# A change to a kernel

A Trainium2 kernel in raw Bass. Each change is traced through the code before it is run; then its result is given, and at the end why.

## The inputs

From the reference program:

~~~python
kernel_name = 'mk_metaformer_d1_conv_nchw384_0df0a3'
~~~

The reference program's inputs, by name, type and shape:

~~~text
x: float32 [8, 384, 32, 32]
L0_conv_qkv_w: float32 [384, 1152]
L0_conv_qkv_b: float32 [1152]
L0_conv_proj_w: float32 [384, 384]
L0_conv_proj_b: float32 [384]
L0_conv_mlp_w1: float32 [2, 192]
L0_conv_mlp_b1: float32 [192]
L0_conv_mlp_w2: float32 [192, 8]
L0_conv_mlp_b2: float32 [8]
L0_ffn_W1: float32 [1536, 384]
L0_ffn_b1: float32 [1536]
L0_ffn_W2: float32 [384, 1536]
L0_ffn_b2: float32 [384]
~~~

## The kernel

This version passes the check below. Parts that the changes do not touch are left out, as marked.

~~~python
from contextlib import ExitStack
import concourse.bass as bass
from concourse import mybir
F32 = mybir.dt.float32
F16 = mybir.dt.float16
BF16 = mybir.dt.bfloat16
I32 = mybir.dt.int32
ALU = mybir.AluOpType
ACT = mybir.ActivationFunctionType
AX_X = mybir.AxisListType.X
ABSMAX = bass.bass_isa.ReduceOp.absmax
P = 128
B, C, HT, WD = 8, 384, 32, 32
N = HT * WD
KC = C // P
HEADS = 8
D = C // HEADS
PAIRS = HEADS // 2
NT = N // P
RT = P // WD
HALF = 512
MLP = max(32, C // 2)
MH = MLP // 2
FF = 4 * C
# ... lines 25 to 29 left out
G1, G2 = FF // GROUPS, C // GROUPS
WS = 16.0
SCALE = D ** -0.5 / (WS * WS)
CS = 2048.0
NR, ND, NDP = HT + NT * RT - RT, 2 * HT - 1, 2 * HT
Z = 6
RING = 3
MX_AT = [0, 3, 3, 3, 3, 3, 1, 0]
QK_ORDER = [0, 3, 1, 4, 2, 5]
PREPARE = {(0, 2): ("mean",), (0, 4): ("var",), (0, 6): ("rstd",),
           (1, 2): ("qk", 0), (1, 4): ("qk", 3), (2, 2): ("qk", 1),
           (2, 4): ("qk", 4), (3, 2): ("qk", 2), (3, 4): ("qk", 5)}
def image_steps(prepare):
    out = []
    for p in range(PAIRS):
        maxima = iter([("m", p + 1, hh, i) for hh in range(2) for i in range(NT)] if p + 1 < PAIRS else [])
        for j in range(NT):
            out += [("s", p, hh, j) for hh in range(2)]
            mx = [next(maxima) for _ in range(MX_AT[j])] if p + 1 < PAIRS else []
            last = (p, j - 1) if j else (p - 1, NT - 1)
            pv = [("pv", *last, f) for f in range(2)] if last[0] >= 0 else []
            for n in range(3):
                out += pv[n:n + 1] + mx[n:n + 1]
            if p > 0 and j < 3:
                out += [[("sums", p - 1), ("ot", p - 1), ("rb", p - 1)][j]]
            if p + 1 < PAIRS and j == NT - 2:
                out += [("ct", p + 1)]
            if (p, j) in PREPARE and (prepare or PREPARE[p, j] in LN_TILES):
                out += [PREPARE[p, j]]
    q = PAIRS - 1
    mx = FIRST_MAX if prepare else []
    v = [[t] if prepare else [] for t in V_TILES]
    out += mx[0:3] + [("pv", q, NT - 1, f) for f in range(2)] + [("sums", q)] + v[0] + mx[3:6] + [("ot", q)]
    out += v[1] + mx[6:9] + v[2] + mx[9:12] + [("rb", q)] + v[3] + mx[12:16]
    out += [("proj", 0)] + ([("ct", PAIRS)] if prepare else []) + [("proj", m) for m in range(1, KC)]
    return out
FIRST_MAX = [("m", PAIRS, hh, i) for hh in range(2) for i in range(NT)]
# ... lines 67 to 73 stand in the diff
    return [t for t in image_steps(prepare) if t[0] not in ("pv", "sums")]
class Round:
    def __init__(self, names, before, times=1, own=()):
        self.uses, self.place = [0] * len(before), {}
        k = 0
        for name in names:
            slot = RING if name in own else k % RING
            k += name not in own
            self.place[name] = (slot, before[slot] + self.uses[slot])
            self.uses[slot] += 1
        self.after = [a + times * u for a, u in zip(before, self.uses)]
        self.n = 0
    def at(self, n):
        self.n = n
        return self
    def count(self, tile):
        slot, c = self.place[tile]
        return slot, (c if isinstance(self.n, int) else self.n * self.uses[slot] + c)
def tile_waits(bufs, ready, free):
    def taken(eng, tile, r):
        slot, c = r.count(tile)
        eng.wait_ge(free[slot], c + 1)
        return bufs[slot], ready[slot]
    def filled(eng, tile, r):
# ... lines 98 to 100 left out
    def read(eng, tile, r, into=None):
        slot, c = r.count(tile)
        if into is None or r.place[into][0] != slot:
            eng.wait_ge(free[slot], c + 2)
    return taken, filled, read
def metaformer(nc, x, qkv_w, qkv_b, proj_w, proj_b, mlp_w1, mlp_b1, mlp_w2, mlp_b2, W1, b1, W2, b2, out):
    x_v = x.rearrange("b (k p) h w -> b p k (h w)", p=P)
    out_v = out.rearrange("b (k p) h w -> b p k (h w)", p=P)
    tab = nc.dram_tensor("tab", (HEADS, ND * NDP), F32, kind="Internal").ap()
    tabr = nc.dram_tensor("tabr", (HEADS, ND * NDP), BF16, kind="Internal").ap()
    win = nc.dram_tensor("win", (WD, HEADS, ND, WD), F32, kind="Internal").ap()
    winr = nc.dram_tensor("winr", (WD, HEADS, ND, WD), BF16, kind="Internal").ap()
    qk_d = nc.dram_tensor("qk_d", (B, 2, 2 * C, N), F16, kind="Internal").ap()
    with ExitStack() as top:
# ... lines 115 to 118 left out
        xn = sbuf(top, "xn", [P, 2, KC, N], F16)
        L = {
            "xc": sbuf(top, "xc", [P, KC, N]),
            "xn": xn,
            "sq": xn[:, :, :, :].rearrange("p s k n -> p (s k n)").bitcast(F32).rearrange("p (k n) -> p k n", n=N),
            "std": sbuf(top, "std", [P, NT]),
            "rstd": sbuf(top, "rstd", [P, NT]),
            "eps": sbuf(top, "eps", [P, 2]),
        }
        ring = [top.enter_context(nc.psum_tensor(f"ring{i}", [P, 2 * HALF], F32)) for i in range(RING)]
        acc = top.enter_context(nc.psum_tensor("acc", [P, 2 * HALF], F32))
        with ExitStack() as att:
            T = {
                "bias": sbuf(att, "bias", [P, HEADS, NR * WD]),
                "wh": sbuf(att, "wh", [P, KC, 3 * C], F16),
                "wl": sbuf(att, "wl", [P, KC, 3 * C], F16),
                "wp": sbuf(att, "wp", [P, PAIRS, C]),
# ... lines 136 to 138 left out
            with ExitStack() as ctx:
                setup_attention(nc, ctx, sbuf, T, L, ident, mean_w, ring, acc, x_v, qkv_w, qkv_b, proj_w, proj_b,
                                mlp_w1, mlp_b1, mlp_w2, mlp_b2, tab, tabr)
            with ExitStack() as ctx:
                attention(nc, ctx, sbuf, T, L, ident, mean_w, ring, acc, x_v, out_v, tab, tabr, win, winr, qk_d)
        with ExitStack() as ffn:
            T = {
                "w1t": sbuf(ffn, "w1t", [P, KC, FF], F16),
                "w2t": sbuf(ffn, "w2t", [P, FK, C], F16),
                "b1s": sbuf(ffn, "b1s", [P, FK]),
                "b2s": sbuf(ffn, "b2s", [P, KC]),
            }
            with ExitStack() as ctx:
                setup_ffn(nc, ctx, sbuf, T, ident, mean_w, ring, acc, W1, b1, W2, b2)
            with ExitStack() as ctx:
                feed_forward(nc, ctx, sbuf, T, L, ident, mean_w, ring, acc, out_v)
def setup_attention(nc, ctx, sbuf, T, L, ident, mean_w, ring, acc, x_v, qkv_w, qkv_b, proj_w, proj_b,
                    mlp_w1, mlp_b1, mlp_w2, mlp_b2, tab, tabr):
    def sem(name):
        return ctx.enter_context(nc.semaphore(name))
    NG, PTS = 8, ND * NDP
    CH = PTS // NG
    wtmp = sbuf(ctx, "wtmp", [P, KC, 3 * C])
    bv = sbuf(ctx, "bv", [P, PAIRS])
    pb0 = sbuf(ctx, "pb0", [P, KC])
    w1s = sbuf(ctx, "w1s", [2, MLP])
    b1c = sbuf(ctx, "b1c", [MH, 2])
    w2c = sbuf(ctx, "w2c", [MH, 2, HEADS])
    b2c = sbuf(ctx, "b2c", [HEADS, 1])
    gx = sbuf(ctx, "gx", [1, PTS])
    grid = sbuf(ctx, "grid", [2, PTS])
# ... lines 170 to 177 stand in the diff
    S = {n: sem("s_" + n) for n in ("x_in", "xc_ready", "sq_ready", "summed", "rstd_ready", "xn_ready", "xh_ready",
                                    "xl_ready")}
    ready, free = ([None] * RING + [sem(f"s_{n}")] for n in ("ready", "free"))
    taken, filled, read = tile_waits([*ring, acc], ready, free)
    r = Round(LN_TILES, [0] * (RING + 1), 1, set(LN_TILES))
    LN_PE = {0: "mean", 3: "var", 4: "rstd"}
    LN_DVE = {0: "mean", 4: "var", 5: "rstd"}
    LN_ACT = {1: "mean", 4: "var", 6: "rstd"}
    W_AT = 2
    block = ctx.enter_context(nc.Block())
    @block.sync
    def _(sp):
        with nc.allow_non_contiguous_dma(reason="biases by partition"):
            sp.dma_start(w1s[:, :], mlp_w1).then_inc(loads, 16)
            sp.dma_start(b1c[:, :], mlp_b1.rearrange("(a p) -> p a", a=2)).then_inc(loads, 16)
            sp.dma_start(w2c[:, :, :], mlp_w2.rearrange("(a p) n -> p a n", a=2)).then_inc(loads, 16)
# ... lines 194 to 209 stand in the diff
        sp.wait_ge(tab_out, 32)
    @block.gpsimd
    def _(pool):
        nc.gpsimd.iota(grid[:, :], [[1, ND], [0, NDP]], base=-(HT - 1), channel_multiplier=0,
                       allow_small_or_imprecise_dtypes=True).then_inc(gridi, 1)
        nc.gpsimd.iota(gx[:, :], [[0, ND], [1, NDP]], base=-(WD - 1), channel_multiplier=0,
                       allow_small_or_imprecise_dtypes=True).then_inc(gridi, 1)
        nc.gpsimd.memset(T["wp"][:, :, :], 0.0).then_inc(pads, 1)
        nc.gpsimd.memset(bv[:, :], 0.0).then_inc(pads, 1)
        nc.gpsimd.memset(mean_w[:, :], 1.0 / C).then_inc(cst, 1)
        nc.gpsimd.memset(ident[:, :], 0.0).then_inc(cst, 1)
        pool.wait_ge(cst, 2)
        nc.gpsimd.affine_select(out=ident[:, :], in_=ident[:, :], compare_op=ALU.not_equal, fill=1.0, base=0,
                                pattern=[[-1, P]], channel_multiplier=1).then_inc(cst, 1)
        nc.gpsimd.memset(eps[:, 0:1], 1e-6).then_inc(cst, 1)
        nc.gpsimd.memset(eps[:, 1:2], 1e-5).then_inc(cst, 1)
        sum_tiles(nc, pool, 0, S, xc, sq)
        layernorm_pool(nc, pool, 0, S, sq, xc, xn)
    @block.scalar
# ... lines 229 to 235 stand in the diff
                act.wait_ge(tabp, c - 1)
            for a in range(2):
                nc.scalar.activation(hid[:, c % 2, a, :], ring[c % 2][0:MH, a * HALF:a * HALF + CH], ACT.Gelu,
                                     bias=b1c[:, a:a + 1]).then_inc(hidr, 1)
            if c in LN_ACT:
                layernorm_act(nc, act, LN_ACT[c], filled, read, 0, r, S, xc, sq, std, eps[:, 0:1], xn)
            if c == W_AT:
                act.wait_ge(wload, 16)
            if 0 <= c - W_AT < KC:
                k = c - W_AT
                nc.scalar.activation(T["wh"][:, k, :], wtmp[:, k, :], ACT.Copy, scale=WS).then_inc(wh_ready, 1)
    @block.tensor
    def _(pe):
        def first_layer(c):
            if c >= 2:
                pe.wait_ge(hidr, 2 * (c - 1))
            for a in range(2):
                last = nc.tensor.matmul(ring[c % 2][0:MH, a * HALF:a * HALF + CH], w1s[:, a * MH:(a + 1) * MH],
# ... lines 254 to 260 stand in the diff
            if c + 1 < NG:
                first_layer(c + 1)
            pe.wait_ge(hidr, 2 * (c + 1))
            if c >= 2:
                pe.wait_ge(tabf, 2 * (c - 1))
            at = (c % 2) * HALF
            for a in range(2):
                last = nc.tensor.matmul(ring[2][0:HEADS, at:at + CH], w2c[:, a, :], hid[:, c % 2, a, :],
                                        start=a == 0, stop=a == 1)
# ... lines 270 to 275 stand in the diff
                last = nc.tensor.matmul(ring[2][:, m:m + 1], T["wp"][:, p, m * P:(m + 1) * P], bv[:, p:p + 1],
                                        start=p == 0, stop=p == PAIRS - 1)
        last.then_inc(pbp, 1)
    @block.vector
    def _(dve):
# ... lines 281 to 287 stand in the diff
            half = ring[2][0:HEADS, (c % 2) * HALF:(c % 2) * HALF + CH]
            nc.vector.tensor_scalar(tab_s[:, c * CH:(c + 1) * CH], half, b2c[:, 0:1], None, ALU.add).then_inc(tabf, 1)
            whole = tabr_s[:, :]
            turned = bass.AP(whole.tensor, whole.offset + PTS - 1 - c * CH, [list(whole.ap[0]), [-1, CH]])
            nc.vector.tensor_scalar(turned, half, b2c[:, 0:1], 1.0 / SCALE, ALU.add, ALU.mult).then_inc(tabf, 1)
            if c in LN_DVE:
                layernorm_dve(nc, dve, LN_DVE[c], filled, read, 0, r, S, xc, std, rstd, xc)
            if 0 <= c - W_AT < KC:
                k = c - W_AT
                dve.wait_ge(wh_ready, k + 1)
                nc.vector.scalar_tensor_tensor(out=T["wl"][:, k, :], in0=wtmp[:, k, :], scalar=WS,
                                               in1=T["wh"][:, k, :], op0=ALU.mult, op1=ALU.subtract)\
                    .then_inc(wdone, 1)
        dve.wait_ge(pbp, 1)
        nc.vector.tensor_tensor(T["pb"][:, :], ring[2][:, 0:KC], pb0[:, :], ALU.add).then_inc(wdone, 1)
def attention(nc, ctx, sbuf, T, L, ident, mean_w, ring, acc, x_v, out_v, tab, tabr, win, winr, qk_d):
    def sem(name):
        return ctx.enter_context(nc.semaphore(name))
    first = Round(PROLOGUE, [0] * RING)
    body = Round(image_tiles(True), first.after, B - 1)
    final = Round(image_tiles(False), body.after)
    bias, wh, wl, wp, qkb, pb = (T[k] for k in ("bias", "wh", "wl", "wp", "qkb", "pb"))
    xc, xn, sq, std, rstd, eps = (L[k] for k in ("xc", "xn", "sq", "std", "rstd", "eps"))
    st = sbuf(ctx, "st", [P, 2, 2, N], F16)
# ... lines 312 to 317 left out
    v = sbuf(ctx, "v", [P, NT, HEADS, 64])
    zp = sbuf(ctx, "zp", [P, Z, N])
    xo = sbuf(ctx, "xo", [P, PAIRS, N])
    cm = sbuf(ctx, "cm", [P, 2, 2 * NT])
    ct = sbuf(ctx, "ct", [2 * NT, 2, P], F16)
    rc = sbuf(ctx, "rc", [P, NT, 2])
    ready = [sem(f"ready{i}") for i in range(RING)]
    free = [sem(f"free{i}") for i in range(RING)]
    taken, filled, read = tile_waits(ring, ready, free)
    names = ("consts", "x_in", "xc_ready", "sq_ready", "summed", "rstd_ready", "xn_ready", "xh_ready", "xl_ready", "win_out",
             "winr_out", "bias_in", "sh_ready", "res_in", "ur_in", "p_ready", "pv_done", "osb_ready", "stored",
             "step", "image")
    S = {n: sem(n) for n in names}
    st_out = [sem(f"st_out{i}") for i in range(2)]
    qk_in = [sem(f"qk_in{i}") for i in range(2)]
    max_in = [sem(f"max_in{i}") for i in range(2)]
    block = ctx.enter_context(nc.Block())
    QK_IN, NTILE = 16 * 6, PAIRS * NT * 2
    def tab_rows(t, h):
        return bass.AP(t.tensor, t.offset + h * ND * NDP + WD - 1, [[NDP, ND], [-1, WD], [1, WD]])
    def store_block(sp, t, im, r):
        read(sp, ("qk", t), r)
        i = QK_ORDER.index(t) % 2
        for s in range(2):
            sp.dma_start(qk_d[bass.ds(im, 1), s, t * P:(t + 1) * P, :].squeeze(0),
                         st[:, i, s, :]).then_inc(st_out[i], 16)
    def load_pair(sp, p, im):
        i, h = p % 2, 2 * p * D
        for s in range(2):
            rows = slice(s * D, (s + 1) * D)
            q = qk_d[bass.ds(im, 1), s, h:h + 2 * D, :].squeeze(0).rearrange("(h d) n -> d h n", d=D)
            sp.dma_start(q2[rows, i, :, :], q).then_inc(qk_in[i], 16)
            for part, dst in ((0, kh), (1, kl)):
                k = qk_d[bass.ds(im, 1), part, C + h:C + h + 2 * D, :].squeeze(0).rearrange("(h d) n -> d h n", d=D)
                sp.dma_start(dst[rows, i, :, :], k).then_inc(qk_in[i], 16)
    def load_window(sp, p):
        for y in range(RT):
            at = (RT - 1 - y) * WD
            sp.dma_start(ur[y * WD:(y + 1) * WD, :, :],
                         winr.rearrange("c h a w -> c h (a w)")[:, 2 * p:2 * p + 2, at:at + NR * WD])\
                .then_inc(S["ur_in"], 16)
    def max_rows(sp, p, r):
        read(sp, ("ct", p), r)
        for hh in range(2):
            sp.dma_start(q2[2 * D:2 * D + 1, p % 2, hh, :],
                         ct[hh * NT:(hh + 1) * NT, p % 2, :]).then_inc(max_in[p % 2], 16)
    @block.sync
    def _(sp):
        def image(b, r, prepare):
            sp.dma_start(xc[:, :, :], x_v[bass.ds(b + 1, 1)].squeeze(0) if prepare else out_v[0])\
                .then_inc(S["x_in"], 16)
            for kind, *at in image_steps(prepare):
                if kind == "qk":
                    store_block(sp, *at, b + 1, r)
                elif kind == "ct":
                    max_rows(sp, *at, r)
                    if at[0] + 1 < PAIRS or prepare:
                        load_window(sp, (at[0] + 1) % PAIRS)
                elif kind == "proj":
                    m, = at
                    read(sp, ("proj", m), r)
                    sp.dma_start(out_v[bass.ds(b, 1), :, m, :].squeeze(0), res[m]).then_inc(S["stored"], 16)
                elif kind == "s" and at[1:] == [1, NT - 1]:
                    p = at[0]
                    if p + 2 < PAIRS or prepare:
                        filled(sp, ("s", p, 1, NT - 1), r)
                        sp.sem_inc(S["image"], 1)
                        if p + 2 >= PAIRS:
                            for i in range(2):
                                sp.wait_ge(st_out[i], b * (32 * KC) + 32 * KC + (32 if p + 2 == PAIRS else 32 * KC))
                        load_pair(sp, (p + 2) % PAIRS, b + (p + 2) // PAIRS)
                    if p == PAIRS - 1:
                        sp.wait_ge(S["stored"], b * (16 * KC) + 1)
                        sp.sem_inc(S["image"], 1)
                        for m in range(KC):
                            sp.dma_start(res[m], x_v[bass.ds(b, 1), :, m, :].squeeze(0)).then_inc(S["res_in"], 16)
        sp.sem_inc(S["stored"], 1)
# ... lines 395 to 407 stand in the diff
            at = (RT - 1 - y) * WD
            sp.dma_start(bias[y * WD:(y + 1) * WD, :, :],
                         win.rearrange("c h a w -> c h (a w)")[:, :, at:at + NR * WD]).then_inc(S["bias_in"], 16)
        max_rows(sp, PAIRS, first.at(0))
        load_window(sp, 1)
        with sp.Fori(0, B - 1) as b:
            image(b, body.at(b), True)
        image(B - 1, final.at(0), False)
        sp.wait_ge(S["stored"], 16 * KC * B + 1)
    @block.gpsimd
    def _(pool):
        nc.gpsimd.memset(v[:, :, :, :], 1.0).then_inc(S["consts"], 1)
        pool.wait_ge(S["consts"], 1)
        nc.gpsimd.memset(kh[2 * D:P, :, :, :], CS).then_inc(S["consts"], 1)
        with pool.Fori(0, B) as b:
            sum_tiles(nc, pool, b, S, xc, sq)
            layernorm_pool(nc, pool, b, S, sq, xc, xn)
    @block.tensor
    def _(pe):
        def scores(p, hh, j, r):
            buf, done = taken(pe, ("s", p, hh, j), r)
            i = p % 2
            for f in range(2):
                cols = slice(f * HALF, (f + 1) * HALF)
                nc.tensor.matmul(buf[:, cols], kh[0:2 * D + 1, i, hh, j * P:(j + 1) * P],
                                 q2[0:2 * D + 1, i, hh, cols], start=True, stop=False)
                last = nc.tensor.matmul(buf[:, cols], kl[0:2 * D, i, hh, j * P:(j + 1) * P],
                                        q2[0:2 * D, i, hh, cols], start=False, stop=True)
            last.then_inc(done, 1)
        def max_scores(p, hh, i, r):
            buf, done = taken(pe, ("m", p, hh, i), r)
            for f in range(2):
                cols = slice(f * HALF, (f + 1) * HALF)
                last = nc.tensor.matmul(buf[:, cols], q2[0:2 * D, p % 2, hh, i * P:(i + 1) * P],
                                        kh[0:2 * D, p % 2, hh, cols], start=True, stop=True)
            last.then_inc(done, 1)
        def max_transpose(p, r):
            buf, done = taken(pe, ("ct", p), r)
            read(pe, ("m", p, 1, NT - 1), r, ("ct", p))
            nc.tensor.transpose(buf[0:2 * NT, 0:P], cm[:, p % 2, :], ident[:, :]).then_inc(done, 1)
        def values(p, j, f, b):
            k = 2 * NT * p + 2 * j
            if f == 0:
                pe.wait_ge(S["p_ready"], b * NTILE + k + 2)
                if j == 0 and p >= 1:
                    pe.wait_ge(S["osb_ready"], b * PAIRS + p)
            cols = slice(f * HALF, (f + 1) * HALF)
            for hh in range(2):
                last = nc.tensor.matmul(acc[64 * hh:64 * hh + 64, cols], v[:, j, 2 * p + hh, :],
                                        zp[:, (k + hh) % Z, cols], start=j == 0, stop=j == NT - 1)
            if f == 1:
                last.then_inc(S["pv_done"], 2)
        def sums_transpose(p, b, r):
            buf, done = taken(pe, ("ot", p), r)
            pe.wait_ge(S["osb_ready"], b * PAIRS + p + 1)
            for i in range(NT):
                last = nc.tensor.transpose(buf[:, i * P:(i + 1) * P], xo[:, p, i * P:(i + 1) * P], ident[:, :])
            last.then_inc(done, 1)
        def sums_broadcast(p, r):
            buf, done = taken(pe, ("rb", p), r)
            read(pe, ("ot", p), r, ("rb", p))
            for i in range(NT):
# ... lines 470 to 475 left out
        def project_qk(t, r, b=None):
            buf, done = taken(pe, ("qk", t), r)
            if b is not None and t == QK_ORDER[0]:
                pe.wait_ge(S["xl_ready"], b * KC + KC)
            for f in range(2):
                cols = slice(f * HALF, (f + 1) * HALF)
                for n, (w, s, k) in enumerate(terms):
                    last = nc.tensor.matmul(buf[:, cols], w[:, k, t * P:(t + 1) * P], xn[:, s, k, cols],
                                            start=n == 0, stop=n == len(terms) - 1)
            last.then_inc(done, 1)
        def project_v(t, r):
            buf, done = taken(pe, ("v", t), r)
            for f in range(2):
                rows = slice((2 * t + f) * P, (2 * t + f + 1) * P)
                for n, (w, s, k) in enumerate(terms):
                    last = nc.tensor.matmul(buf[:, f * HALF:f * HALF + C], xn[:, s, k, rows], w[:, k, 2 * C:3 * C],
                                            start=n == 0, stop=n == len(terms) - 1)
            last.then_inc(done, 1)
        def project_out(m, r):
            buf, done = taken(pe, ("proj", m), r)
            if m == 0:
                read(pe, ("rb", PAIRS - 1), r, ("proj", 0))
            for f in range(2):
                cols = slice(f * HALF, (f + 1) * HALF)
                for p in range(PAIRS):
                    last = nc.tensor.matmul(buf[:, cols], wp[:, p, m * P:(m + 1) * P], xo[:, p, cols],
                                            start=p == 0, stop=p == PAIRS - 1)
            last.then_inc(done, 1)
        def image(b, r, prepare):
            for kind, *at in image_steps(prepare):
                if kind == "s":
                    p, hh, j = at
                    if (hh, j) == (0, 0):
                        pe.wait_ge(max_in[p % 2], b * 64 + 32 * (p // 2 + 1))
                    scores(p, hh, j, r)
                elif kind == "m":
                    p, hh, i = at
                    if (hh, i) == (0, 0):
                        pe.wait_ge(qk_in[p % 2], b * (2 * QK_IN) + QK_IN * (p // 2 + 1))
                    max_scores(p, hh, i, r)
                elif kind == "ct":
                    max_transpose(*at, r)
                elif kind == "pv":
                    values(*at, b)
                elif kind == "ot":
                    sums_transpose(*at, b, r)
                elif kind == "rb":
                    sums_broadcast(*at, r)
                elif kind == "qk":
                    project_qk(*at, r, b)
                elif kind == "v":
                    project_v(*at, r)
                elif kind == "proj":
                    project_out(*at, r)
# ... lines 530 to 544 stand in the diff
        image(B - 1, final.at(0), False)
    @block.scalar
    def _(act):
        def exps(p, hh, j, r):
            k = 2 * NT * p + 2 * j + hh
            read(act, ("s", p, hh, j), r)
            nc.scalar.activation(zp[:, k % Z, :], zp[:, k % Z, :], ACT.Exp).then_inc(S["p_ready"], 1)
        def max_evac(p, r):
            buf, done = filled(act, ("ct", p), r)
            nc.scalar.activation(ct[:, p % 2, :], buf[0:2 * NT, 0:P], ACT.Copy, scale=-1.0 / CS).then_inc(done, 1)
        def qk_high(t, im, r):
            buf, _ = filled(act, ("qk", t), r)
            n = QK_ORDER.index(t)
            if n >= 2:
                act.wait_ge(st_out[n % 2], im * (32 * KC) + 32 * (n // 2))
            nc.scalar.activation(st[:, n % 2, 0, :], buf[:, :], ACT.Identity, bias=qkb[:, t:t + 1])\
                .then_inc(S["sh_ready"], 1)
        def v_evac(t, r):
            buf, done = filled(act, ("v", t), r)
            for f in range(2):
                last = nc.scalar.activation(v[:, 2 * t + f, :, 0:D],
                                            buf[:, f * HALF:f * HALF + C].rearrange("p (h d) -> p h d", d=D),
                                            ACT.Copy, scale=1.0 / WS)
            last.then_inc(done, 1)
        def image(b, r, prepare):
            for kind, *at in image_steps(prepare):
                if kind == "s":
                    exps(*at, r)
                elif kind == "sums":
                    p, = at
                    act.wait_ge(S["pv_done"], b * NTILE + 2 * NT * (p + 1))
                    nc.scalar.activation(xo[:, p, :], acc[:, :], ACT.Copy).then_inc(S["osb_ready"], 1)
                elif kind == "ct":
                    max_evac(*at, r)
                elif kind == "qk":
                    if at[0] == QK_ORDER[0]:
                        act.wait_ge(S["stored"], b * (16 * KC) + 1)
                    qk_high(*at, b + 1, r)
                elif kind == "v":
                    v_evac(*at, r)
                elif (kind,) in LN_TILES:
                    layernorm_act(nc, act, kind, filled, read, b, r, S, xc, sq, std,
# ... lines 587 to 599 stand in the diff
    @block.vector
    def _(dve):
        def softmax_in(p, hh, j, b, r):
            buf, done = filled(dve, ("s", p, hh, j), r)
            k = 2 * NT * p + 2 * j + hh
            if k >= Z:
                dve.wait_ge(S["pv_done"], b * NTILE + k - Z + 1)
            at = (NT - 1 - j) * RT * WD
            nc.vector.scalar_tensor_tensor(out=zp[:, k % Z, :], in0=buf[:, :], scalar=SCALE,
                                           in1=bias[:, 2 * p + hh, at:at + N], op0=ALU.mult, op1=ALU.add)\
                .then_inc(done, 1)
        def row_max(p, hh, i, r):
            buf, done = filled(dve, ("m", p, hh, i), r)
            at = (NT - 1 - i) * RT * WD
            n = hh * NT + i
            dve.sem_inc(S["step"], 1)
            nc.vector.tensor_tensor_reduce(out=buf[:, :], in0=buf[:, :], in1=ur[:, hh, at:at + N],
                                           scale=1.0, scalar=-3.0e38, op0=ALU.add, op1=ALU.max,
                                           accum_out=cm[:, p % 2, n:n + 1]).then_inc(done, 1)
        def qk_low(t, im, r):
            n = QK_ORDER.index(t)
            dve.wait_ge(S["sh_ready"], im * (2 * KC) + n + 1)
            buf, done = filled(dve, ("qk", t), r)
            nc.vector.scalar_tensor_tensor(out=st[:, n % 2, 1, :], in0=buf[:, :], scalar=qkb[:, t:t + 1],
                                           in1=st[:, n % 2, 0, :], op0=ALU.add, op1=ALU.subtract).then_inc(done, 1)
        def sums_inverse(p, r):
            buf, done = filled(dve, ("ot", p), r)
            nc.vector.reciprocal(rc[:, :, :], buf[:, :].rearrange("p (i c) -> p i c", c=P)[:, :, D:D + 65:64])\
# ... lines 628 to 631 left out
        def image(b, r, prepare):
            late = []
            for kind, *at in image_steps(prepare):
                if kind == "s":
                    softmax_in(*at, b, r)
                    for t in late:
                        qk_low(t, b + 1, r)
                    late = []
                elif kind == "m":
                    p, hh, i = at
                    if (hh, i) == (0, 0):
                        dve.wait_ge(S["ur_in"], b * (64 * PAIRS) + 64 * (p + 1))
                    row_max(p, hh, i, r)
                elif kind == "ot":
                    sums_inverse(*at, r)
                elif kind == "rb":
                    normalise(*at, r)
                elif kind == "qk":
                    late += at
                elif kind == "proj":
                    m, = at
                    if m == 0:
                        dve.wait_ge(S["res_in"], b * (16 * KC) + 16 * KC)
                    buf, done = filled(dve, ("proj", m), r)
                    nc.vector.scalar_tensor_tensor(out=res[m], in0=buf[:, :], scalar=pb[:, m:m + 1],
                                                   in1=res[m], op0=ALU.add, op1=ALU.add).then_inc(done, 1)
# ... lines 658 to 668 stand in the diff
        image(B - 1, final.at(0), False)
def layernorm_pe(nc, pe, kind, taken, im, r, S, sq, mean_w, ident, rstd):
    buf, done = taken(pe, (kind,), r)
    if kind == "mean":
        pe.wait_ge(S["summed"], im * (2 * KC - 2) + KC - 1)
        for f in range(2):
            cols = slice(f * HALF, (f + 1) * HALF)
            last = nc.tensor.matmul(buf[:, cols], mean_w[:, :], sq[:, 0, cols], start=True, stop=True)
    elif kind == "var":
        pe.wait_ge(S["summed"], im * (2 * KC - 2) + 2 * KC - 2)
        for i in range(NT):
            last = nc.tensor.matmul(buf[:, i:i + 1], sq[:, 0, i * P:(i + 1) * P], mean_w[:, 0:1],
                                    start=True, stop=True)
    else:
        pe.wait_ge(S["rstd_ready"], im + 1)
        for i in range(NT):
            last = nc.tensor.matmul(buf[:, i * P:(i + 1) * P], rstd[:, i:i + 1].to_broadcast([P, P]), ident[:, :],
                                    start=True, stop=True)
    last.then_inc(done, 1)
def layernorm_act(nc, act, kind, filled, read, im, r, S, xc, sq, std, eps, xn):
    if kind == "var":
        buf, done = filled(act, ("var",), r)
        nc.scalar.activation(std[:, :], buf[:, 0:NT], ACT.Sqrt, bias=eps).then_inc(done, 1)
        return
    for k in range(KC):
        if k == KC - 1:
            read(act, (kind,), r)
        if kind == "mean":
            if k < KC - 1:
                act.wait_ge(S["xc_ready"], im * (KC - 1) + k + 1)
            nc.scalar.activation(sq[:, k, :], xc[:, k, :], ACT.Square).then_inc(S["sq_ready"], 1)
        else:
            if k < KC - 1:
                act.wait_ge(S["xn_ready"], im * (KC - 1) + k + 1)
            nc.scalar.activation(xn[:, 0, k, :], xc[:, k, :], ACT.Copy).then_inc(S["xh_ready"], 1)
def layernorm_dve(nc, dve, kind, filled, read, im, r, S, x, std, rstd, xc, ks=range(KC)):
    if kind == "var":
        read(dve, ("var",), r)
        nc.vector.reciprocal(rstd[:, :], std[:, :]).then_inc(S["rstd_ready"], 1)
        return
    for k in ks:
        buf, done = filled(dve, (kind,), r)
        if kind == "mean":
            nc.vector.tensor_tensor(xc[:, k, :], x[:, k, :], buf[:, :], ALU.subtract)\
                .then_inc(S["xc_ready"] if k < KC - 1 else done, 1)
        else:
            if k == 0:
                dve.wait_ge(S["sq_ready"], im * KC + KC)
            nc.vector.tensor_tensor(xc[:, k, :], xc[:, k, :], buf[:, :], ALU.mult)\
                .then_inc(S["xn_ready"] if k < KC - 1 else done, 1)
def sum_tiles(nc, pool, im, S, x, sq):
    pool.wait_ge(S["x_in"], im * 16 + 16)
# ... lines 721 to 725 left out
def layernorm_pool(nc, pool, im, S, sq, xc, xn):
# ... lines 727 to 730 left out
        nc.gpsimd.tensor_tensor(sq[:, 0, :], sq[:, 0, :], sq[:, k, :], ALU.add).then_inc(S["summed"], 1)
    for k in range(KC):
        pool.wait_ge(S["xh_ready"], im * KC + k + 1)
        nc.gpsimd.tensor_tensor(xn[:, 1, k, :], xc[:, k, :], xn[:, 0, k, :], ALU.subtract).then_inc(S["xl_ready"], 1)
def setup_ffn(nc, ctx, sbuf, T, ident, mean_w, ring, acc, W1, b1, W2, b2):
    def sem(name):
        return ctx.enter_context(nc.semaphore(name))
    mats = ((W1, FK, C, G1, T["w1t"]), (W2, KC, FF, G2, T["w2t"]))
    w = [sbuf(ctx, f"w{i}", [P, m[1], m[2]]) for i, m in enumerate(mats)]
    sg = [sbuf(ctx, f"sg{i}", [P, m[1], m[2]], F16) for i, m in enumerate(mats)]
    mask = [sbuf(ctx, f"mask{i}", [P, m[1], GROUPS]) for i, m in enumerate(mats)]
    prod = [sbuf(ctx, f"prod{i}", [P, m[1], GROUPS]) for i, m in enumerate(mats)]
    rs = [sbuf(ctx, f"rs{i}", [P, m[1]]) for i, m in enumerate(mats)]
    gs = [sbuf(ctx, f"gs{i}", [P, GROUPS]) for i, m in enumerate(mats)]
    gm = [sbuf(ctx, f"gm{i}", [P, GROUPS]) for i, m in enumerate(mats)]
    rm = [sbuf(ctx, f"rm{i}", [P, m[1]]) for i, m in enumerate(mats)]
    live = [sbuf(ctx, f"live{i}", [P, m[1]]) for i, m in enumerate(mats)]
    idh = sbuf(ctx, "idh", [P, P], F16)
    w_in, b_in, masks, sums, group, chain, signs, tp, tc = (
        sem(n) for n in ("w_in", "b_in", "masks", "sums", "group", "chain", "signs", "tp", "tc"))
    block = ctx.enter_context(nc.Block())
    blocks = [(i, r, c) for i, m in enumerate(mats) for r in range(m[1]) for c in range(m[2] // P)]
    lots = [blocks[n:n + 4] for n in range(0, len(blocks), 4)]
    @block.sync
    def _(sp):
        for i, m in enumerate(mats):
# ... lines 757 to 762 left out
    def _(pool):
        n = 0
        for i, m in enumerate(mats):
# ... lines 766 to 774 left out
    def _(act):
        nc.scalar.activation(idh[:, :], ident[:, :], ACT.Copy).then_inc(signs, 1)
        for i, m in enumerate(mats):
# ... lines 778 to 781 left out
    def _(dve):
# ... lines 783 to 790 left out
        for i, m in enumerate(mats):
# ... lines 792 to 797 left out
            link(nc.vector.tensor_scalar(gm[i][:, :], acc[:, HALF * i:HALF * i + GROUPS], -float(C) / (m[3] * m[2]),
# ... lines 799 to 804 left out
        for i, m in enumerate(mats):
# ... lines 806 to 810 left out
        for q, lot in enumerate(lots):
            dve.wait_ge(tp, q + 1)
            for n, (i, r, c) in enumerate(lot):
# ... lines 814 to 817 left out
    def _(pe):
# ... lines 819 to 824 left out
        for q, lot in enumerate(lots):
            if q >= RING:
                pe.wait_ge(tc, q - RING + 1)
            for n, (i, r, c) in enumerate(lot):
# ... lines 829 to 831 left out
def feed_forward(nc, ctx, sbuf, T, L, ident, mean_w, ring, acc, out_v):
    def sem(name):
        return ctx.enter_context(nc.semaphore(name))
    own = set(LN_TILES)
    first = Round(F1_TILES, [0] * (RING + 1), 1, own)
    body = Round(F2_TILES + LN_TILES + F1_TILES, first.after, FB - 1, own)
# ... lines 838 to 845 left out
    xc, xn, std, rstd, eps = (L[k] for k in ("xc", "xn", "std", "rstd", "eps"))
# ... lines 847 to 856 left out
    ready = [sem(f"fready{i}") for i in range(RING + 1)]
    free = [sem(f"ffree{i}") for i in range(RING + 1)]
    taken, filled, read = tile_waits([*ring, acc], ready, free)
    names = ("t_in", "x_in", "xc_ready", "sq_ready", "summed", "rstd_ready", "xn_ready", "xh_ready", "xl_ready",
# ... lines 861 to 863 left out
    S = {n: sem("f_" + n) for n in names}
# ... lines 865 to 874 left out
    def _(sp):
        def image(b, i, r, more):
            if more:
                sp.dma_start(t[:, 1 - i, :, :], out_v[bass.ds(b + 1, 1)].squeeze(0)).then_inc(S["x_in"], 16)
# ... lines 879 to 886 left out
    def _(pool):
# ... lines 888 to 892 left out
        with pool.Fori(0, FB - 1, 2) as b:
            for i in range(2):
                sum_tiles(nc, pool, b + i, S, t[:, 1 - i, :, :], sq)
                all_max(b + i, 0)
                layernorm_pool(nc, pool, b + i, S, sq, xc, xn)
# ... lines 898 to 901 left out
    def _(pe):
# ... lines 903 to 934 left out
        first_layer(first.at(0))
        in_pairs(pe, image, final_image)
    @block.scalar
    def _(act):
# ... lines 939 to 942 left out
        def image(b, i, r, more):
            act.wait_ge(S["s_ready0"], b + 1)
            for k in range(FK):
                nc.scalar.activation(y[:, k, :], y[:, k, :], ACT.Gelu, scale=sc[:, 0:1]).then_inc(S["g_ready"], 1)
                if more and k in LN_ACT:
                    layernorm_act(nc, act, LN_ACT[k], filled, read, b, r, S, xc, sq, std, eps[:, 1:2], xn)
# ... lines 949 to 955 left out
        first_layer(first.at(0))
        in_pairs(act, image, final_image)
    @block.vector
    def _(dve):
# ... lines 960 to 972 left out
        def first_layer(r, os):
            for o in os:
                read(dve, ("f1", o), r)
# ... lines 976 to 985 left out
        def image(b, i, r, more):
            for k in range(FK):
                hidden(b, k)
                if more and k in LN_DVE:
                    kind, ks = LN_DVE[k]
                    layernorm_dve(nc, dve, kind, filled, read, b, r, S, t[:, 1 - i, :, :], std, rstd, xc, ks)
            for m in range(KC):
                read(dve, ("f2", m), r)
# ... lines 994 to 1006 left out
        first_layer(first.at(0), range(FK))
# ... lines 1008 to 1012 left out
_OUTS = [((B, C, HT, WD), "float32")]
def kernel(**inputs):
# ... lines 1015 to 1024 left out
    for i, (shape, dtype) in enumerate(_OUTS):
# ... lines 1026 to 1031 left out
~~~

## The check

Each version is built for the chip and then run in the instruction-level simulator with its race detector on. The run must end, and the outputs must be finite and agree with the reference within bounds. A version can fail by a data race, a semaphore race, a deadlock, NaN or inf, wrong values, a read of memory that it has not written, or a refusal by the build. The simulator fills memory that was never written with NaN and refuses most reads of bytes that still belong to an earlier tile.

## Change 1, to the kernel above

~~~diff
--- before.py
+++ after.py
@@ -67,7 +67,9 @@
 LN_TILES = [("mean",), ("var",), ("rstd",)]
 QK_TILES = [("qk", t) for t in QK_ORDER]
 V_TILES = [("v", t) for t in range(NT // 2)]
-PROLOGUE = QK_TILES + V_TILES + FIRST_MAX + [("ct", PAIRS)]
+PROLOGUE = (QK_TILES[0:4] + FIRST_MAX[0:3] + QK_TILES[4:5] + FIRST_MAX[3:6] + QK_TILES[5:6] + FIRST_MAX[6:10]
+            + V_TILES[0:1] + FIRST_MAX[10:13] + V_TILES[1:2] + FIRST_MAX[13:16] + V_TILES[2:3] + [("ct", PAIRS)]
+            + V_TILES[3:4])
 F1_TILES = [("f1", o) for o in range(FK)]
 F2_TILES = [("f2", m) for m in range(KC)]
 def image_tiles(prepare):
@@ -170,8 +172,8 @@
     hid = sbuf(ctx, "hid", [MH, 2, 2, CH])
     tab_s = sbuf(ctx, "tab_s", [HEADS, PTS])
     tabr_s = sbuf(ctx, "tabr_s", [HEADS, PTS], BF16)
-    loads, wload, cst, pads, gridi, grid_in, gridf = (
-        sem(n) for n in ("loads", "wload", "cst", "pads", "gridi", "grid_in", "gridf"))
+    loads, wp_in, wload, cst, pads, gridi, grid_in, gridf = (
+        sem(n) for n in ("loads", "wp_in", "wload", "cst", "pads", "gridi", "grid_in", "gridf"))
     wh_ready, hidp, hidr, tabp, tabf = (sem(n) for n in ("wh_ready", "hidp", "hidr", "tabp", "tabf"))
     tab_out, pbp, wdone = (sem(n) for n in ("tab_out", "pbp", "wdone"))
     xc, xn, sq, std, rstd, eps = (L[k] for k in ("xc", "xn", "sq", "std", "rstd", "eps"))
@@ -194,16 +196,16 @@
             sp.dma_start(b2c[:, :], mlp_b2.rearrange("(p a) -> p a", a=1)).then_inc(loads, 16)
             sp.dma_start(T["qkb"][:, :], qkv_b[0:2 * C].rearrange("(k p) -> p k", p=P)).then_inc(loads, 16)
             sp.dma_start(pb0[:, :], proj_b.rearrange("(k p) -> p k", p=P)).then_inc(loads, 16)
-            sp.dma_start(xc[:, :, :], x_v[0]).then_inc(S["x_in"], 16)
             sp.wait_ge(gridi, 2)
             sp.dma_start(grid[1:2, :], gx[:, :]).then_inc(grid_in, 16)
+            sp.dma_start(xc[:, :, :], x_v[0]).then_inc(S["x_in"], 16)
             sp.dma_start(wtmp[:, :, :], qkv_w.rearrange("(k p) n -> p k n", p=P)).then_inc(wload, 16)
             sp.wait_ge(pads, 2)
             for t in range(2):
                 sp.dma_start(T["wp"][64 * t:64 * t + D, :, :],
-                             proj_w.rearrange("(p t d) n -> t d p n", t=2, d=D)[t]).then_inc(loads, 16)
+                             proj_w.rearrange("(p t d) n -> t d p n", t=2, d=D)[t]).then_inc(wp_in, 16)
                 sp.dma_start(bv[64 * t:64 * t + D, :],
-                             qkv_b[2 * C:3 * C].rearrange("(p t d) -> t d p", t=2, d=D)[t]).then_inc(loads, 16)
+                             qkv_b[2 * C:3 * C].rearrange("(p t d) -> t d p", t=2, d=D)[t]).then_inc(wp_in, 16)
         sp.wait_ge(tabf, 2 * NG)
         sp.dma_start(tab, tab_s[:, :]).then_inc(tab_out, 16)
         sp.dma_start(tabr[:, 0:PTS - 1], tabr_s[:, 1:PTS]).then_inc(tab_out, 16)
@@ -229,7 +231,7 @@
     def _(act):
         act.sem_inc(free[RING], 1)
         act.wait_ge(cst, 5)
-        act.wait_ge(loads, 16 * 10)
+        act.wait_ge(loads, 16 * 6)
         for c in range(NG):
             act.wait_ge(hidp, c + 1)
             if c >= 2:
@@ -254,7 +256,7 @@
                                         grid[:, c * CH:(c + 1) * CH], start=True, stop=True)
             last.then_inc(hidp, 1)
         pe.wait_ge(cst, 5)
-        pe.wait_ge(loads, 16 * 10)
+        pe.wait_ge(loads, 16 * 6)
         pe.wait_ge(gridf, 1)
         first_layer(0)
         for c in range(NG):
@@ -270,6 +272,7 @@
             last.then_inc(tabp, 1)
             if c in LN_PE:
                 layernorm_pe(nc, pe, LN_PE[c], taken, 0, r, S, sq, mean_w, ident, rstd)
+        pe.wait_ge(wp_in, 16 * 4)
         pe.wait_ge(tabf, 2 * NG)
         for m in range(KC):
             for p in range(PAIRS):
@@ -281,7 +284,7 @@
         dve.wait_ge(gridi, 1)
         dve.wait_ge(grid_in, 16)
         nc.vector.tensor_scalar(grid[:, :], grid[:, :], 1.0 / (HT - 1), None, ALU.mult).then_inc(gridf, 1)
-        dve.wait_ge(loads, 16 * 10)
+        dve.wait_ge(loads, 16 * 6)
         nc.vector.tensor_scalar(T["qkb"][:, :], T["qkb"][:, :], WS, None, ALU.mult).then_inc(wdone, 1)
         for c in range(NG):
             dve.wait_ge(tabp, c + 1)
@@ -395,13 +398,16 @@
         for t, dst, out in ((tabr, winr, "winr_out"), (tab, win, "win_out")):
             for h in range(HEADS):
                 sp.dma_start(dst[:, h].rearrange("c a w -> a c w"), tab_rows(t, h)).then_inc(S[out], 16)
-        for _, t in QK_TILES:
+        for n, (_, t) in enumerate(QK_TILES):
             store_block(sp, t, 0, first.at(0))
+            if n == 1:
+                for i in range(2):
+                    sp.wait_ge(st_out[i], 32)
+                load_pair(sp, 0, 0)
+                sp.wait_ge(S["winr_out"], 16 * HEADS)
+                load_window(sp, 0)
         for i in range(2):
             sp.wait_ge(st_out[i], 32 * KC)
-        load_pair(sp, 0, 0)
-        sp.wait_ge(S["winr_out"], 16 * HEADS)
-        load_window(sp, 0)
         load_pair(sp, 1, 0)
         sp.wait_ge(S["win_out"], 16 * HEADS)
         for y in range(RT):
@@ -530,15 +536,18 @@
                 elif (kind,) in LN_TILES:
                     layernorm_pe(nc, pe, kind, taken, b, r, S, sq, mean_w, ident, rstd)
         r = first.at(0)
-        pe.wait_ge(S["consts"], 2)
-        for _, t in QK_TILES:
-            project_qk(t, r)
-        for t in range(NT // 2):
-            project_v(t, r)
-        pe.wait_ge(qk_in[0], QK_IN)
-        for _, *at in FIRST_MAX:
-            max_scores(*at, r)
-        max_transpose(PAIRS, r)
+        for kind, *at in PROLOGUE:
+            if kind == "qk":
+                project_qk(*at, r)
+            elif kind == "v":
+                project_v(*at, r)
+            elif kind == "m":
+                if at[1:] == [0, 0]:
+                    pe.wait_ge(S["consts"], 2)
+                    pe.wait_ge(qk_in[0], QK_IN)
+                max_scores(*at, r)
+            else:
+                max_transpose(*at, r)
         read(pe, ("v", NT // 2 - 1), r)
         with pe.Fori(0, B - 1) as b:
             image(b, body.at(b), True)
@@ -587,13 +596,15 @@
                                   eps[:, 0:1] if prepare else eps[:, 1:2], xn)
         for f in free:
             act.sem_inc(f, 1)
-        act.wait_ge(S["consts"], 2)
         r = first.at(0)
-        for _, t in QK_TILES:
-            qk_high(t, 0, r)
-        for t in range(NT // 2):
-            v_evac(t, r)
-        max_evac(PAIRS, r)
+        for kind, *at in PROLOGUE:
+            if kind == "qk":
+                qk_high(*at, 0, r)
+            elif kind == "v":
+                act.wait_ge(S["consts"], 2)
+                v_evac(*at, r)
+            elif kind == "ct":
+                max_evac(*at, r)
         with act.Fori(0, B - 1) as b:
             image(b, body.at(b), True)
         image(B - 1, final.at(0), False)
@@ -658,11 +669,13 @@
                 elif (kind,) in LN_TILES:
                     layernorm_dve(nc, dve, kind, filled, read, b, r, S, xc, std, rstd, xc)
         r = first.at(0)
-        for _, t in QK_TILES:
-            qk_low(t, 0, r)
-        dve.wait_ge(S["ur_in"], 64)
-        for _, *at in FIRST_MAX:
-            row_max(*at, r)
+        for kind, *at in PROLOGUE:
+            if kind == "qk":
+                qk_low(*at, 0, r)
+            elif kind == "m":
+                if at[1:] == [0, 0]:
+                    dve.wait_ge(S["ur_in"], 64)
+                row_max(*at, r)
         dve.wait_ge(S["bias_in"], 16 * RT)
         with dve.Fori(0, B - 1) as b:
             image(b, body.at(b), True)
~~~

### Trace

1. Hunks in order.
   - `PROLOGUE` is reordered: V tiles and row maxima interleave, and `("ct", PAIRS)` now comes before `V_TILES[3:4]`.
   - Setup gains semaphore `wp_in`.
   - SP in setup: the `xc` load moves behind the `grid[1:2]` load, and four loads (`wp`, `bv`) count on `wp_in`.
   - ACT, PE and DVE in setup wait `loads` for 16 * 6, and PE adds `wp_in` 16 * 4.
   - SP in attention: `load_pair(0)` and `load_window(0)` move to just after the second QK store.
   - PE, ACT and DVE prologues walk `PROLOGUE`, and the `consts` waits move.

2. Does 16 * 6 cover the early operands? The `loads` DMAs are `w1s`, `b1c`, `w2c`, `b2c`, `qkb`, `pb0`: six, total 96. DVE's `qkb` and `pb0`, ACT's `b1c` and PE's `w1s`, `w2c` are all among them. The other four, `wp` and `bv` twice each, add 64 to `wp_in`. PE waits for 64 before the only setup matmuls that read them. The memsets of both precede the loads through `pads`. Both waits ask for every increment, so partial DMA counts cannot meet them.

3. The `xc` load still increments `x_in`, which `sum_tiles` awaits. SP's `gridi` wait depends only on the two iotas, so the later position adds no cycle.

4. Ring slots, by position modulo 3. Slot 0: qk0, qk4, M2, M4, M6, M9, M11, M13, V2. Slot 1: qk3, M0, qk2, M5, M7, V0, M12, M14, ct. Slot 2: qk1, M1, M3, qk5, M8, M10, V1, M15, V3. Nine uses each, so `first.after` stays [9, 9, 9], as with the old 27 tiles. Names are looked up in `place`, so all engines agree on the counts.

5. Can the early pair load deadlock? After n = 1, SP has stored t = 0 (`st_out[0]` = 32) and t = 3 (`st_out[1]` = 32), and waits for 32 on each. `load_pair(0, 0)` reads rows 0:96 and 384:480, which lie in blocks 0 and 3. Then SP awaits `winr_out` 128, whose DMAs were already issued. PE can run qk1 and qk4 meanwhile; ACT's qk_high for n = 2 and 3 needs 32 on each `st_out`, which arrives. M0 awaits `qk_in[0]` 96 (six DMAs) and DVE awaits `ur_in` 64. For n = 4 ACT needs `st_out[0]` 64, produced by SP's n = 2 store, which follows the window load and needs only slot 2 free >= 2. SP's n = 4 store needs free[1] >= 4 (qk3, M0, qk2), all reachable. No cycle appears.

6. The moved `consts` waits. Pool fills `v` and then `kh[2 * D:P]`. PE now waits for 2 before M0, and the earlier `project_qk` calls read neither. ACT waits for 2 before each `v_evac`, its first write of `v`. Later `scores` reads the CS row after PE's wait. These close.

7. DVE order: `qk_low` still waits `sh_ready` n + 1, with n rising 0 to 5 on ACT and DVE alike. ACT runs qk x 6, V0, V1, V2, ct, V3, which is PE's order of those tiles. `max_transpose` waits on M15 (slot 2, c = 7): free[2] >= 9. It has slot 1, so the `into` exemption does not apply. `cm` is ready.

8. What did the old place of ct after all V tiles order? The buffer `sq` is `xn` under another view: `"sq": xn[...].bitcast(F32)`. Per partition, `sq[:, 0, :]` is 1024 fp32 = bytes 0 to 4095, which are `xn[:, 0, 0, :]` and `xn[:, 0, 1, :]` (2048 bytes each). `project_v(3)` reads `xn[:, s, k, rows]` with rows 768 to 1023, so for s = 0 bytes 1536 to 2047 and 3584 to 4095 are inside that range.

9. Who writes `sq[:, 0, :]` next? Pool enters its loop with `sum_tiles(nc, pool, b, S, xc, sq)`, whose printed gate is `pool.wait_ge(S["x_in"], im * 16 + 16)`. Its inner lines are left out, but `layernorm_pe` "mean" waits `summed` KC - 1 and then reads `sq[:, 0, cols]`, with no other producer of that sum before it, so `sum_tiles` puts the image sum there. It receives no ring `free` handle.

10. When does `x_in` reach 16? SP runs `max_rows(sp, PAIRS, first.at(0))`, waiting free[1] >= 10 (ct evacuated), then `load_window(sp, 1)`, then `image(0)` whose first line loads `xc` with `x_in`. The old PE order was V0..V3, maxima, ct; PE matmuls complete in program order per the Trainium skill's TensorE page, so a finished ct meant V3 had read `xn`. Now V3 is issued after ct. Its slot 2 needs free[2] >= 9, given by M15, so V3 runs while ACT evacuates ct and SP goes on. The signal Pool receives comes through ct, not V3.

11. Does another line restore it? `read(pe, ("v", NT // 2 - 1), r)` holds PE only. SP's waits before the `xc` load are `st_out` 96, `win_out` and ct; none depends on V3. `bias_in` is awaited by DVE only. ACT's later writes to `sq` follow its V3 evacuation, so they are ordered; Pool's in `sum_tiles` are not. In later images the step list puts `("ct", PAIRS)` after `("proj", 0)`, hence after all V tiles, and SP also reads the proj tiles before its next `xc` load. The hole is in the prologue only.

12. Could time hide it? The `xc` load of 1.5 MiB takes several µs by the Trainium skill's DMA rates, so V3 may well be over first and the values come out right. That is not an order: no semaphore chain joins V3's reads to Pool's writes.

13. The semaphores and slots hold. The fault found is an unordered write by Pool to `sq[:, 0, :]` against PE's V3 reads of the aliased `xn`, on image 0's prologue. The detector should report it; wrong values are less likely, because the DMA delay usually covers V3. The forecast is a data race. The remaining doubts are the omitted lines of `sum_tiles` and a detector that judges only by actual times.

Verdict before the run: it fails with a data race (chance of passing: 17 in 100).

### Result

The version failed with a data race.

~~~text
RaceCondition: Single-core race (core 0)
WRITE(xn) without proper synchronization with prior op READ(xn) which is PE instruction #264, but this WRITE is only synchronized with PE instructions through #257.
Prior Instruction I-966 :  PE Matmult out=[dt.float32@ring2_set:[[1024, 128], [1, 384]]] in=[dt.float16@wl_set+768:[[3456, 128], [1, 384]], dt.float16@xn_set+768:[[6144, 128], [1, 128]]] start_tensor_calc=False stop_tensor_calc=False tile_size=(128, 128) tile_position=(0, 0) 
Current Instruction I-703 :  PL TensorTensor wait:S[x_in]>=R[Pool_tmp_700] out=[dt.float32@xn_set:[[3072, 128], [1, 1024]]] in=[dt.float32@xc_set:[[3072, 128], [1, 1024]], dt.float32@xc_set+1024:[[3072, 128], [1, 1024]]] op=AluOpType.add  update:S[summed]++1
~~~

## Trying a fix

Steps 8 to 11 found it: PE #264 is a V3 matmul (`ring2`, `xn`+768); Pool's `sq` write waits only for `x_in`, reaching PE #257. The new `PROLOGUE` order caused it. The image load must follow V3's evacuation; a wait on SP keeps that order.

~~~diff
--- before.py
+++ after.py
@@ -417,4 +417,5 @@
         max_rows(sp, PAIRS, first.at(0))
         load_window(sp, 1)
+        read(sp, ("v", NT // 2 - 1), first.at(0))
         with sp.Fori(0, B - 1) as b:
             image(b, body.at(b), True)
~~~

SP now waits for free[2] >= 10, V3's evacuation by ACT, before the load that raises `x_in`, so Pool's write follows V3's reads. V3 needs only M15's release, and ACT needs no later SP work, so no cycle appears. The next increment of free[2] follows a PE take at 10, so the count is safe. A second fault behind the first remains possible but is not visible in the printed lines. Chance of passing: 90 in 100.

The patched version passed the check.

The run confirms the cause and the one added line; the patched version was not run on a chip. The line cures the fault: a counted wait now joins V tile 3's reads to Pool's write, and the whole reordering stays. It gives up the overlap of the next `xc` load with V tile 3 and its evacuation. That is more than the fault asks: only Pool's first write to `sq` must follow V tile 3's reads, not the load itself, and the end of the reads is enough without the evacuation. In later images V tile 3 already precedes ct, so no other printed place needs the same wait.

## Why change 1 failed

The rule is the message's: a write must be synchronised with the earlier reads of the same bytes. The overview page of the Trainium skill calls unsynchronised access by two engines a real hazard. Before the change, SP's wait for ct also covered V tile 3, since ct came after every V tile in PE's order. On a chip the 1.5 MiB load would likely hide the fault, but nothing ensures that.

The trace in hindsight. The forecast was right. Steps 8 to 10 decided it: the `xn`/`sq` alias, and ct taken as the signal while V tile 3 is issued later.

Step 11 is false in "SP's waits before the `xc` load are `st_out` 96, `win_out` and ct": SP also waits for `st_out` 32, `winr_out` 128 and the six QK reads. None depends on V tile 3, so its conclusion stands, and the patched version adds the wait that was missing.

Step 9 inferred the write from left-out lines of `sum_tiles`; the message shows it. The doubt about a detector judging only by times is settled, since the report speaks of synchronisation.

To carry over. When tiles on an in-order engine are reordered, list every signal that had stood for the completion of earlier tiles, and check that each reader of a buffer, under any of its names, is still ordered before the buffer's next writer, by that signal or by another wait.
